# A change to a kernel

A Trainium2 kernel in raw Bass. Each change is traced through the code before it is run; then its result is given, and at the end why.

## The kernel

This version passes the check below. Parts that the changes do not touch are left out, as marked.

~~~python
from contextlib import ExitStack
import numpy as np
import concourse.bass as bass
from concourse import mybir
F32, BF16, F16, F8, I32 = (mybir.dt.float32, mybir.dt.bfloat16, mybir.dt.float16,
                           mybir.dt.float8e4, mybir.dt.int32)
ALU = mybir.AluOpType
ACT = mybir.ActivationFunctionType
AX = mybir.AxisListType
LAYERS = 12
CLEAR_BEFORE = (2, 5, 8)
B, S, D = 8, 128, 128
H, DH = 16, 8
HH = 4
HALF = 8
# ... lines 16 to 25 left out
def after(eng, sem, count):
    if not isinstance(count, int) or count > 0:
        eng.wait_ge(sem, count)
class Scope:
# ... lines 30 to 36 left out
    def sb(self, name, shape, dt=F32):
        return self.stack.enter_context(self.nc.sbuf_tensor(f"{self.name}_{name}", shape, dt))
    def ps(self, name, shape, dt=F32):
        return self.stack.enter_context(self.nc.psum_tensor(f"{self.name}_{name}", shape, dt))
    def sem(self, name):
        sem = self.nc.alloc_semaphore(f"{self.name}_{name}")
        Scope.sems.append(sem)
        return sem
def clear_semaphores(nc):
    nc.clear_and_free_semaphores(Scope.sems)
    Scope.sems.clear()
    nc.all_engine_barrier()
def inverse_root(pool, cm, var, out, eps_set, out_set, count):
    n = out.shape[1]
    pool.tensor_tensor(out, var, cm.eps[:, 0:n], ALU.add).then_inc(eps_set, 1)
# ... lines 52 to 55 left out
def bcast_mid(ap, n):
    return ap.unsqueeze(1).broadcast_to([ap.shape[0], n, ap.shape[1]])
def bcast_last(ap, n):
    return ap.unsqueeze(2).broadcast_to([ap.shape[0], ap.shape[1], n])
COLS = {
    "const": [("ident", 128), ("head4", 4), ("head16", 16), ("pre_head", 8), ("cos", 128), ("sin", 128),
              ("causal", 128), ("apart", 128), ("not_first", 1), ("minus_half", 8), ("eps", 8),
              ("sel32", 32)],
    "l0a": [("l0a_wq", 128), ("l0a_wk", 128), ("l0a_wv", 128), ("l0a_gamma", 1), ("l0a_beta", 1)],
    "l0x": [("l0x_wq", 128), ("l0x_wk", 128), ("l0x_wv", 128), ("l0x_wo", 128), ("l0x_bq", 1), ("l0x_bk", 1),
            ("l0x_bv", 1), ("l0x_bo", 128), ("gammas", 16)],
    "l1x": [(f"l1x_{n}", 128) for n in ("wq", "wk", "wv", "wo")] + [("l1x_bq", 1), ("l1x_bk", 1), ("l1x_bv", 1), ("l1x_bo", 128)],
    "l2x": [(f"l2x_{n}", 128) for n in ("wq", "wk", "wv", "wo")] + [("l2x_bq", 1), ("l2x_bk", 1), ("l2x_bv", 1), ("l2x_bo", 128)],
# ... lines 69 to 75 stand in the diff
            ("l2a_bc_w", 64), ("l2a_bc_b", 1), ("l2a_A", 32), ("l2a_Dp", 2), ("l2a_out_w", 256)],
# ... lines 77 to 84 stand in the diff
    for seg, items in COLS.items():
        first = n
        for name, k in items:
            at[name] = (n, k)
            n += k
        spans[seg] = (first, n)
    rows, m = {}, 0
    for name, k in ROWS:
        rows[name] = (m, k)
        m += k
    return at, spans, n, rows, m
class LayerNorm:
    def __init__(self, sc):
# ... lines 98 to 101 left out
        self.xn = sc.sb("ln_xn", [128, D])
# ... lines 103 to 109 left out
        self.xT_set = sc.sem("ln_xT_set")
        self.x_stored = sc.sem("ln_x_stored")
    def dve_stats(self, dve, nc, cm, y, b):
        after(dve, self.xn_set, b)
        nc.vector.tensor_tensor(self.r[:], y, cm.x[:, b, :], ALU.add).then_inc(self.y_read, 1)
        dve.wait_ge(self.y_read, b + 1)
        nc.vector.bn_stats(self.stats[:], self.r[:]).then_inc(self.step, 1)
        cm.stand_alone(dve)
        dve.wait_ge(self.step, b + 1)
        nc.vector.bn_aggr(self.mv[:], self.stats[:]).then_inc(self.var_set, 1)
    def dve_scale(self, dve, nc, cm, b):
        dve.wait_ge(self.rstd_set, b + 1)
        after(dve, self.xT_mm, b)
        after(dve, self.x_stored, b)
        nc.vector.tensor_scalar(self.xn[:], self.r[:], self.mv[:, 0:1], self.rstd[:], ALU.subtract,
                                ALU.mult).then_inc(self.xn_set, 1)
    def pe_transpose(self, nc, pe, cm, out, b):
        pe.wait_ge(self.xn_set, b + 1)
        after(pe, self.xT_set, b)
        nc.tensor.transpose(out, self.xn[:], cm.ident).then_inc(self.xT_mm, 1)
    def act_copy(self, act, nc, cm, out, b):
        act.wait_ge(self.xT_mm, b + 1)
        nc.scalar.activation(cm.xT[:, b, :], out, ACT.Copy).then_inc(self.xT_set, 1)
    def pool_store(self, pool, cm, b):
        pool.wait_ge(self.var_set, b + 1)
        inverse_root(pool, cm, self.mv[:, 1:2], self.rstd[:], self.eps_set, self.rstd_set, b + 1)
        pool.wait_ge(self.xn_set, b + 1)
        pool.tensor_copy(cm.x[:, b, :], self.xn[:]).then_inc(self.x_stored, 1)
def residual_norm(nc, cm, name, y, nT_ps):
    PART = B // 2
    with Scope(nc, name) as sc:
        r = sc.sb("r", [128, B, D])
        stats, mv, rstd = sc.sb("stats", [128, B, 6]), sc.sb("mv", [128, B, 2]), sc.sb("rstd", [128, B])
        r_set, stats_set, mv_set, eps_set, rstd_set, xn_set, xT_mm, xT_set = (
            sc.sem(n) for n in ("r_set", "stats_set", "mv_set", "eps_set", "rstd_set", "xn_set", "xT_mm", "xT_set"))
        halves = [slice(0, PART), slice(PART, B)]
        with nc.Block() as block:
            @block.vector
            def _(dve):
                for n, half in enumerate(halves):
                    nc.vector.tensor_tensor(r[:, half, :], y[:, half, :], cm.x[:, half, :], ALU.add).then_inc(r_set, 1)
# ... lines 151 to 156 left out
                for n, half in enumerate(halves):
                    dve.wait_ge(rstd_set, n + 1)
                    for b in range(half.start, half.stop):
                        nc.vector.tensor_scalar(cm.x[:, b, :], r[:, b, :], mv[:, b, 0:1], rstd[:, b:b + 1],
                                                ALU.subtract, ALU.mult).then_inc(xn_set, 1)
            @block.gpsimd
            def _(pool):
                for n, half in enumerate(halves):
                    pool.wait_ge(mv_set, PART * (n + 1))
                    inverse_root(pool, cm, mv[:, half, 1], rstd[:, half], eps_set, rstd_set, n + 1)
            @block.tensor
            def _(pe):
                for b in range(B):
                    pe.wait_ge(xn_set, b + 1)
                    nc.tensor.transpose(nT_ps[:, b, :], cm.x[:, b, :], cm.ident).then_inc(xT_mm, 1)
            @block.scalar
            def _(act):
# ... lines 174 to 180 stand in the diff
    scale = DH ** -0.5
    w = lambda n: cm.col(f"{name}_{n}")
    r = lambda n: cm.row(f"{name}_{n}")
    with Scope(nc, name) as sc:
        bankA, bankB, bankC, bankD = (sc.ps(f"bank{c}", [128, 512]) for c in "ABCD")
        scores = sc.ps("scores", [128, 2, HALF, S])
        qk_ps = bankA[:].rearrange("p (n t) -> p n t", n=4)
        v_ps, y_ps = bankC[:, 0:D], bankC[:, D:2 * D]
        oT_ps, nT_ps = bankD[:, 0:D], bankD[:, D:2 * D]
        sums_ps = bankB[:].rearrange("p (g t) -> p g t", g=HH)
        sums_q = bankB[:].rearrange("p (h e) -> p h e", e=32)
        q = sc.sb("q", [128, S])
        km = sc.sb("km", [128, HH, S])
        vsrc = sc.sb("vsrc", [128, S])
        v = sc.sb("v", [128, H, 32])
        mx = sc.sb("mx", [128, 2, HALF])
        W = S + 1 if distance else S
        prob_wide = sc.sb("prob", [128, 2, HALF, W])
        prob = prob_wide[:, :, :, 0:S]
        probT = sc.sb("probT", [128, 2, HALF, S])
        rz = sc.sb("rz", [128, H])
        sums = sc.sb("sums", [128, HH, S])
        o = sc.sb("o", [128, D])
        oT = sc.sb("oT", [128, D])
        ln = LayerNorm(sc)
        if rope:
            turned = sc.sb("turned", [128, 2, S])
        if prefix:
            pre_ps = bankA[:, 0:HALF * PRE].rearrange("p (h m) -> p h m", m=PRE)
            preT_ps = bankD[0:HALF * PRE, 2 * D:2 * D + S]
            kpre = sc.sb("kpre", [128, H, PRE])
            vpre = sc.sb("vpre", [HALF * PRE, 2, HALF, 32])
            mpre = sc.sb("mpre", [128, 2, HALF])
            ppre = sc.sb("ppre", [128, 2, HALF, PRE])
            ppreT = sc.sb("ppreT", [128, 2, S])
# ... lines 216 to 222 left out
        consts_set, zero_set = sc.sem("consts_set"), sc.sem("zero_set")
        vsrc_set = sc.sem("vsrc_set")
        qk_mm = sc.sem("qk_mm")
        qk_set = sc.sem("qk_set")
        v_mm, v_set = sc.sem("v_mm"), sc.sem("v_set")
        scores_mm = sc.sem("scores_mm")
        max_set, diff_set, prob_set = sc.sem("max_set"), sc.sem("diff_set"), sc.sem("prob_set")
        probT_mm, probT_set = sc.sem("probT_mm"), sc.sem("probT_set")
        o_mm, recip_set, o_set = sc.sem("o_mm"), sc.sem("recip_set"), sc.sem("o_set")
        sums_set, sums_mm = sc.sem("sums_set"), sc.sem("sums_mm")
        oT_mm, oT_set, y_mm = sc.sem("oT_mm"), sc.sem("oT_set"), sc.sem("y_mm")
        skip_set = sc.sem("skip_set")
        turn_set = sc.sem("turn_set")
        preT_mm, preT_set = sc.sem("preT_mm"), sc.sem("preT_set")
        dist_dve, dist_act = sc.sem("dist_dve"), sc.sem("dist_act")
        (first_set, left_set, product_set, zsum_set, inverse_set, root_set, zroot_set, coef_set, exponent_set,
         effect_set, scaled_set, max2_set, second_set) = (sc.sem(n) if distance else None for n in (
             "first_set", "left_set", "product_set", "zsum_set", "inverse_set", "root_set", "zroot_set", "coef_set",
             "exponent_set", "effect_set", "scaled_set", "max2_set", "second_set"))
        ahead_mm, aheadT_mm, aheadT_set = (sc.sem(n) if distance else None for n in
                                           ("ahead_mm", "aheadT_mm", "aheadT_set"))
        bias_mask = cm.masks[mask] if mask else None
        with nc.Block() as block:
            @block.gpsimd
            def _(pool):
                if kv == "ctx":
                    pool.wait_ge(cm.ctx_loaded, 16)
                pool.memset(v[:], 0.0).then_inc(zero_set, 1)
                pool.wait_ge(zero_set, 1)
                pool.memset(v[:, :, DH:DH + 1], 1.0).then_inc(consts_set, 1)
                pool.tensor_copy(vsrc[:], kvT[:, 0, :]).then_inc(vsrc_set, 1)
                if project:
                    cm.need(pool, name)
                    pool.tensor_tensor(cm.x[:], cm.x[:], bcast_mid(w("bo"), B), ALU.add).then_inc(skip_set, 1)
                with pool.Fori(1, B) as b:
                    pool.wait_ge(v_mm, b)
                    pool.tensor_copy(vsrc[:], kvT[:, b, :]).then_inc(vsrc_set, 1)
# ... lines 260 to 262 left out
            def _(pe):
                cm.need(pe, name)
                if kv == "ctx":
                    pe.wait_ge(cm.ctx_loaded, 16)
                def project_qk(b):
# ... lines 268 to 270 left out
                    last = nc.tensor.matmul(qk_ps[:, 0, :], w("wq"), xT[:, b, :], start=True, stop=True)
                    last = nc.tensor.matmul(qk_ps[:, 1, :], w("wk"), kvT[:, b, :], start=True, stop=True)
                    if rope:
                        nc.tensor.matmul(qk_ps[:, 2, :], w("wq2"), xT[:, b, :], start=True, stop=True)
                        last = nc.tensor.matmul(qk_ps[:, 3, :], w("wk2"), kvT[:, b, :], start=True, stop=True)
                    last.then_inc(qk_mm, 1)
                def project_v(b):
# ... lines 278 to 280 left out
                    mm = nc.tensor.matmul(v_ps, vsrc[:], w("wv"), start=True, stop=not prefix)
                    if prefix:
                        mm = nc.tensor.matmul(v_ps, cm.ones_row, r("bv"), start=False, stop=True)
                    mm.then_inc(v_mm, 1)
                def score(b, half):
                    pe.wait_ge(qk_set, b + 1)
# ... lines 287 to 289 left out
                    bank = lambda g: scores[:, half, HH * (g % 2):HH * (g % 2) + HH, :]
# ... lines 291 to 296 left out
                    for g in pair:
                        rows = slice(32 * g, 32 * g + 32)
# ... lines 299 to 308 left out
                def transpose_probs(b, half):
                    pe.wait_ge(prob_set, 2 * b + half + 1)
                    for h in range(HALF):
                        mm = nc.tensor.transpose(scores[:, half, h, :], prob[:, half, h, :], cm.ident)
                        if distance and h == HH - 1:
                            mm.then_inc(aheadT_mm, 1)
                    mm.then_inc(probT_mm, 1)
# ... lines 316 to 323 left out
                def weigh(b, half):
# ... lines 325 to 343 left out
                def transpose_sums(b):
                    pe.wait_ge(sums_set, b + 1)
                    for g in range(HH):
                        mm = nc.tensor.transpose(bankB[:, g * 128:(g + 1) * 128], sums[:, g, :], cm.ident)
                    mm.then_inc(sums_mm, 1)
                def transpose_out(b, more_prefix):
                    pe.wait_ge(o_set, b + 1)
                    after(pe, ln.xT_set, b)
                    if prefix:
                        pe.wait_ge(preT_set, 2 * b + 2 + more_prefix)
                    nc.tensor.transpose(oT_ps, o[:], cm.ident).then_inc(oT_mm, 1)
                def project_out(b, more_v):
                    pe.wait_ge(oT_set, b + 1)
                    pe.wait_ge(v_set, b + 1 + more_v)
                    after(pe, ln.y_read, b)
                    nc.tensor.matmul(y_ps, oT[:], w("wo"), start=True, stop=True).then_inc(y_mm, 1)
# ... lines 360 to 409 left out
                def copy_v(b):
                    act.wait_ge(v_mm, b + 1)
                    after(act, o_mm, 2 * b)
                    nc.scalar.activation(v[:, :, 0:DH], v_ps.rearrange("p (h e) -> p h e", e=DH),
                                         ACT.Copy).then_inc(v_set, 1)
# ... lines 415 to 430 left out
                def exponential(b, half):
                    act.wait_ge(second_set if distance else diff_set, 2 * b + half + 1)
                    if prefix:
                        nc.scalar.activation(ppre[:, half, :, :], ppre[:, half, :, :], ACT.Exp, scale=scale)
                    nc.scalar.activation(prob[:, half, :, :], prob[:, half, :, :], ACT.Exp,
                                         scale=scale).then_inc(prob_set, 1)
                def copy_sums(b):
                    act.wait_ge(o_mm, 2 * b + 2)
                    after(act, sums_mm, b)
                    nc.scalar.activation(sums[:], sums_ps, ACT.Copy).then_inc(sums_set, 1)
# ... lines 441 to 504 left out
                    nc.vector.tensor_tensor(kpre[:], bcast_mid(w("pk"), H), bcast_last(cm.col("head16"), PRE),
                                            ALU.mult).then_inc(consts_set, 1)
# ... lines 507 to 553 left out
                        nc.vector.tensor_tensor(km[:], bcast_mid(k_flat[:], HH), bcast_last(cm.col("head4"), S),
                                                ALU.mult).then_inc(qk_set, 1)
                        return
                    if bias:
                        nc.vector.tensor_scalar(q[:], qk_ps[:, 0, :], w("bq"), None, ALU.add)
# ... lines 559 to 669 left out
                    sc_k = sc.sb("k_flat", [128, S])
# ... lines 671 to 679 left out
        y_ps, nT_ps, b2_ps = sc.ps("y_ps", [128, B, D]), sc.ps("nT_ps", [128, B, S]), sc.ps("b2_ps", [128, 512])
# ... lines 681 to 686 left out
        h_mm, h_set, y_mm, y_set = sc.sem("h_mm"), sc.sem("h_set"), sc.sem("y_mm"), sc.sem("y_set")
# ... lines 688 to 691 left out
                nc.vector.tensor_copy(b2h[:], cm.row("l0f_b2")).then_inc(set_up, 1)
# ... lines 693 to 727 left out
EXPERTS, EF = 8, 64
# ... lines 729 to 735 left out
        y_ps, nT_ps = sc.ps("y_ps", [128, B, D]), sc.ps("nT_ps", [128, B, S])
# ... lines 737 to 746 left out
        rows = lambda c: slice(0, 128 if c < CH3 else EF)
# ... lines 748 to 852 left out
        y_ps, nT_ps = (proj_ps[:, n:n + 2, :].rearrange("p n (b d) -> p (n b) d", d=D) for n in (0, 2))
# ... lines 854 to 961 left out
DI, CH, ST = 256, 2, 16
# ... lines 963 to 981 left out
        zeroed, mm = sc.sem("zeroed"), sc.sem("mm")
# ... lines 983 to 994 left out
            def _(pool):
                pool.memset(xz[:], 0.0).then_inc(zeroed, 1)
                pool.memset(decay[:], 0.0).then_inc(zeroed, 1)
# ... lines 998 to 1071 left out
                    nc.tensor.matmul(y_ps, cm.ones_row, cm.row("l2a_out_b"), start=False,
                                     stop=True)
# ... lines 1074 to 1208 left out
        gb_ps, nT_ps = sc.ps("gb_ps", [128, 512]), sc.ps("nT_ps", [128, B, S])
# ... lines 1210 to 1216 left out
            def _(pool):
                cm.need(pool, "const")
                pool.wait_ge(mv_set, B)
                inverse_root(pool, cm, mv[:, :, 1], rstd[:], eps_set, rstd_set, 1)
            @block.tensor
            def _(pe):
                nc.tensor.matmul(gb_ps[:, 0:2 * D], cm.ones_row, cm.row("l1f_ln"), start=True,
                                 stop=True).then_inc(gb_mm, 1)
# ... lines 1225 to 1245 left out
J = S + MEM
TOPK = 64
QK_SCALE = 10.0
TCH = H * E1 // 128
ROWS_K = 16
# ... lines 1251 to 1258 left out
        rows = sc.sb("rows", [128, S, J])
# ... lines 1260 to 1266 left out
        v_ps = t_ps
        kT_ps = d_ps[:].rearrange("p a n -> p (a n)")
        wq, wk, wv = (sc.sb(n, [128, H * E1]) for n in ("wq", "wk", "wv"))
# ... lines 1270 to 1286 left out
            def _(sp):
                for t, name, sem in ((wq, "l1a_wq", wq_in), (wk, "l1a_wk", wk_in), (wv, "l1a_wv", wv_in)):
                    sp.dma_start(t[:], cm.A[name]).then_inc(sem, 16)
                with sp.Fori(0, B) as b:
                    sp.wait_ge(dots_act, 3 * b + 3)
                    sp.wait_ge(dots_dve, 3 * b + 3)
                    sp.dma_start(scores_dram[b].rearrange("g i j -> i g j"), dots[:]).then_inc(stored, 16)
                sp.wait_ge(stored, 16 * B)
            @block.gpsimd
            def _(pool):
                cm.need(pool, "const")
                pool.wait_ge(mem_dve, 2)
                pool.tensor_tensor(mem_norm[:], mem_norm[:], cm.minus_half[0:32, 0:2], ALU.pow).then_inc(mem_inv, 1)
# ... lines 1300 to 1440 left out
        pre, post = sc.sb("pre", [128, 128]), sc.sb("post", [128, 128])
        score, weight = sc.sb("score", [128, 2, ROWS_K * J]), sc.sb("weight", [128, 2, ROWS_K * J])
# ... lines 1443 to 1460 left out
            def _(sp):
                for k in ORDER_K:
                    r = slice(ROWS_K * k, ROWS_K * (k + 1))
                    sp.dma_start(rows[:, r, :], scores_dram.rearrange("b g i j -> (b g) i j")[:, r, :]) \
                        .then_inc(loaded_rows[k], 16)
                sp.wait_ge(mem_set, BLOCKS_K)
                sp.dma_start(mem_dram, mem_w[:]).then_inc(mem_stored, 16)
                sp.wait_ge(mem_stored, 16)
# ... lines 1469 to 1632 left out
def mixed_output(nc, cm, mem_dram, rows, v_all):
    with Scope(nc, "l1o") as sc:
        o_ps = [sc.ps(f"o_ps{n}", [128, 1024]) for n in range(2)]
        g_ps = sc.ps("g_ps", [128, 1024])
        y_ps, nT_ps = sc.ps("y_ps", [128, 512]), sc.ps("nT_ps", [128, 512])
        ln = LayerNorm(sc)
        wg, wo = sc.sb("wg", [128, H * E1]), sc.sb("wo", [128, TCH, D])
# ... lines 1640 to 1643 left out
        (w_in, mem_in, wo_set, g_mm, g_add, g_set, o_mm, og_set, y_mm) = (sc.sem(n) for n in names)
        flat = lambda z: z[:].rearrange("p c t -> p (c t)")
        chunk = lambda z, c: z[:, c * 128:(c + 1) * 128]
        with nc.Block() as block:
            @block.sync
            def _(sp):
                for t, name in ((wg, "l1a_wg"), (wo, "l1a_wo"), (mem_v, "l1a_mv")):
                    sp.dma_start(t[:], cm.A[name]).then_inc(w_in, 16)
                sp.dma_start(mem_w[:], mem_dram.rearrange("(b h) m i -> (h m) b i", b=B)).then_inc(mem_in, 16)
            @block.gpsimd
            def _(pool):
                with pool.Fori(0, B) as b:
                    ln.pool_store(pool, cm, b)
            @block.tensor
            def _(pe):
# ... lines 1659 to 1677 left out
                for b in range(B + 1):
                    if b < B:
# ... lines 1680 to 1685 left out
                        for h in range(H):
                            at = E1 * (h % 2)
                            mm = nc.tensor.matmul(chunk(o_ps[b % 2], h // 2)[at:at + E1, :],
                                                  v_all[:, b, h * E1:(h + 1) * E1], rows[:, :, b * H + h],
                                                  start=False, stop=True, skip_group_check=True,
                                                  tile_position=(0, at))
# ... lines 1692 to 1700 left out
            def _(act):
                for b in range(B):
                    act.wait_ge(g_add, b + 1)
                    nc.scalar.activation(flat(gate), flat(gate), ACT.Sigmoid).then_inc(g_set, 1)
                    if b >= 2:
                        ln.act_copy(act, nc, cm, nT_ps[:, 0:D], b - 2)
                for p in (B - 2, B - 1):
                    ln.act_copy(act, nc, cm, nT_ps[:, 0:D], p)
            @block.vector
            def _(dve):
                dve.wait_ge(w_in, 48)
                nc.vector.tensor_tensor(wo[:], wo[:], bcast_last(cm.col("l1a_hs"), D), ALU.mult).then_inc(wo_set, 1)
                def bias(b):
# ... lines 1714 to 1719 left out
                for b in range(B + 1):
                    if b < B:
                        dve.wait_ge(g_set, b + 1)
                        dve.wait_ge(o_mm, b + 1)
                        if b:
                            dve.wait_ge(y_mm, b)
# ... lines 1726 to 1728 left out
                    if b:
                        dve.wait_ge(y_mm, b)
                        ln.dve_stats(dve, nc, cm, y_ps[:, 0:D], b - 1)
                        ln.dve_scale(dve, nc, cm, b - 1)
def load_and_norm(nc, cm, load, set_masks):
    with Scope(nc, "ln_in") as sc:
# ... lines 1735 to 1739 left out
        with nc.Block() as block:
            @block.sync
            def _(sp):
                load(sp)
            @block.vector
            def _(dve):
# ... lines 1746 to 1752 left out
                for b in range(B):
                    nc.vector.tensor_scalar(xh[:, b, :], cm.x[:, b, :], mv[:, b, 0:1], rstd[:, b:b + 1],
                                            ALU.subtract, ALU.mult).then_inc(xh_set, 1)
                set_masks(dve)
            @block.gpsimd
            def _(pool):
                cm.need(pool, "const")
                pool.wait_ge(mv_set, B)
                inverse_root(pool, cm, mv[:, :, 1], rstd[:], eps_set, rstd_set, 1)
            @block.tensor
            def _(pe):
                cm.need(pe, "const")
                for b in range(B):
                    pe.wait_ge(xh_set, b + 1)
                    nc.tensor.transpose(xhT[:, b // 2, b % 2 * S:(b % 2 + 1) * S], xh[:, b, :],
                                        cm.ident).then_inc(xhT_mm, 1)
            @block.scalar
            def _(act):
                cm.need(act, "l0a")
                for b in range(0, B, 2):
                    act.wait_ge(xhT_mm, b + 2)
                    nc.scalar.activation(cm.xnT[:, b:b + 2, :], xhT[:, b // 2, 0:2 * S], ACT.Identity,
                                         scale=cm.col("l0a_gamma"), bias=cm.col("l0a_beta")).then_inc(xnT_set, 1)
def program(nc, A, out):
    at, spans, n_cols, rows, n_rows = offsets()
    with ExitStack() as ctx:
        sb = lambda name, shape, dt=F32: ctx.enter_context(nc.sbuf_tensor(name, shape, dt))
        sem = lambda name: ctx.enter_context(nc.semaphore(name))
        cm = Common()
        cm.A = A
        pack, row_pack = sb("pack", [128, n_cols]), sb("row_pack", [1, n_rows])
        cm.x, cm.xT, ctxT = (sb(n, [128, B, S]) for n in ("x_tok", "xT", "ctxT"))
# ... lines 1785 to 1787 left out
        ident_bf = sb("ident_bf", [128, 128], BF16)
        cm.ctxT, cm.pdiff, cm.ident_bf = ctxT, pdiff[:], ident_bf
        cm.col = lambda name: pack[:, at[name][0]:at[name][0] + at[name][1]]
        cm.row = lambda name: row_pack[:, rows[name][0]:rows[name][0] + rows[name][1]]
        cm.ident, cm.minus_half, cm.eps = cm.col("ident"), cm.col("minus_half"), cm.col("eps")
        cm.gammas = cm.col("gammas")
        cm.ones_row = cm.row("ones")
        cm.masks = {"causal": mask_f[:, 0, :], "ic1": mask_f[:, 1, :], "ik0": mask_f[:, 2, :]}
        cm.x_loaded, out_stored, masks_set = sem("x_loaded"), sem("out_stored"), sem("masks_set")
        masks_loaded, rows_loaded = sem("masks_loaded"), sem("rows_loaded")
        ctx_loaded, pdiff_loaded = sem("ctx_loaded"), sem("pdiff_loaded")
        cm.ctx_loaded, cm.pdiff_loaded = ctx_loaded, pdiff_loaded
        loaded = {seg: sem(f"loaded_{seg}") for seg in spans}
        def need(eng, seg):
            eng.wait_ge(loaded[seg], 16)
        def stand_alone(eng):
            eng.wait_ge(cm.x_loaded, 16)
        cm.need, cm.stand_alone = need, stand_alone
        def load(sp):
# ... lines 1807 to 1812 left out
            sp.dma_start(mask_i[:], A["masks"].rearrange("n i j -> i n j")).then_inc(masks_loaded, 16)
            sp.dma_start(row_pack[:], A["row_pack"]).then_inc(rows_loaded, 16)
            sp.dma_start(ctxT[:], A["ctxT"].rearrange("b d t -> d b t")).then_inc(ctx_loaded, 16)
# ... lines 1816 to 1820 left out
        def set_masks(dve):
            cm.need(dve, "const")
            dve.wait_ge(masks_loaded, 16)
            nc.vector.tensor_copy(ident_bf[:], cm.ident).then_inc(masks_set, 1)
            nc.vector.tensor_scalar(mask_f[:, 0, :], cm.col("causal"), NEG, None, ALU.mult).then_inc(masks_set, 1)
            nc.vector.tensor_scalar(mask_f[:, 1:3, :], mask_i[:], 0, NEG, ALU.is_equal,
                                    ALU.mult).then_inc(masks_set, 1)
            dve.wait_ge(rows_loaded, 16)
        Scope.sems.clear()
        with Scope(nc, "l0") as sc:
            cm.xnT = sc.sb("xnT", [128, B, S])
            load_and_norm(nc, cm, load, set_masks)
            attention(nc, cm, "l0a", mask="causal", project=False, src="xn")
        for layer in range(1, LAYERS):
# ... lines 1835 to 1841 stand in the diff
                mixed_attention(nc, cm)
            if layer == 4:
                attention(nc, cm, "l1x", kv="ctx", bias=True, mask="ik0")
            if layer == 5:
                chosen_tokens_ffn(nc, cm)
            if layer == 6:
                state_space(nc, cm)
            if layer == 7:
                attention(nc, cm, "l2x", kv="ctx", bias=True)
# ... lines 1851 to 1860 left out
            def _(sp):
                sp.dma_start(out.rearrange("b t d -> t b d"), cm.x[:]).then_inc(out_stored, 16)
                sp.wait_ge(out_stored, 16)
def layout(I):
    f = np.float32
    p = np.arange(128)
    at, spans, n_cols, rows, n_rows = offsets()
    freq = 1.0 / 10000.0 ** (np.arange(0, DH, 2, dtype=f) / DH)
    angle = freq.astype(f)[(p % DH) // 2][:, None] * np.arange(S, dtype=f)[None, :]
    c = {
# ... lines 1871 to 1880 left out
        "minus_half": np.full((128, 8), -0.5, f),
        "sel32": (p[:, None] % 32 == np.arange(32)).astype(f),
    }
    w = np.asarray(I["L0_attn_w_qkv"])
    c |= {"l0a_wq": w[0:128].T, "l0a_wk": w[128:256].T, "l0a_wv": w[256:384].T,
          "l0a_gamma": I["L0_attn_gamma"][:, None], "l0a_beta": I["L0_attn_beta"][:, None]}
    r = {"ones": np.ones((1, 128), f)}
    def plain(name, full, wq, wk, wv, wo, bq, bk, bv, bo, turn):
        t = (lambda a: a.T) if turn else (lambda a: a)
        for key, n in (("wq", wq), ("wk", wk), ("wv", wv), ("wo", wo)):
# ... lines 1891 to 1900 stand in the diff
    plain("l1x", "L1_xattn", "Wq", "Wk", "Wv", "Wo", "bq", "bk", "bv", "bo", True)
    plain("l2x", "L2_xattn", "w_q", "w_k", "w_v", "w_o", "b_q", "b_k", "b_v", "b_o", True)
    plain("l3a", "L3_attn", "Wq", "Wk", "Wv", "Wo", "bq", "bk", "bv", "bo", False)
    for n in ("q", "k"):
        c[f"l3a_w{n}2"] = c[f"l3a_w{n}"][:, p ^ 1]
        c[f"l3a_b{n}2"] = c[f"l3a_b{n}"][p ^ 1]
    plain("l3x", "L3_xattn", "Wq", "Wk", "Wv", "Wo", "bq", "bk", "bv", "bo", False)
    c["l3x_pk"] = np.asarray(I["L3_xattn_prefix_k"]).transpose(0, 2, 1).reshape(128, PRE)
    pv = np.asarray(I["L3_xattn_prefix_v"]).reshape(2, HALF * PRE, DH)
    for half in range(2):
# ... lines 1911 to 1916 stand in the diff
        pack[0:c[name].shape[0], a:a + k] = c[name].reshape(c[name].shape[0], k)
    row_pack = np.zeros((1, n_rows), f)
    for name, (a, k) in rows.items():
        row_pack[:, a:a + k] = r[name]
    mem_v = np.zeros((H, MEM, H, E1), f)
    for h in range(H):
        mem_v[h, :, h, :] = np.asarray(I["L1_attn_mem_v"])[h]
    return {"l1a_wq": np.asarray(I["L1_attn_Wq"]), "l1a_wk": np.asarray(I["L1_attn_Wk"]),
            "l1a_wv": np.asarray(I["L1_attn_Wv"]), "l1a_wg": np.asarray(I["L1_attn_Wg"]),
# ... lines 1926 to 1973 left out
~~~

## The check

Each version is built for the chip and then run in the instruction-level simulator with its race detector on. The run must end, and the outputs must be finite and agree with the reference within bounds. A version can fail by a data race, a semaphore race, a deadlock, NaN or inf, wrong values, a read of memory that it has not written, or a refusal by the build. The simulator fills memory that was never written with NaN and refuses most reads of bytes that still belong to an earlier tile. The race detector takes semaphore waits and drains, with what follows from them, as order. Queue order serves between TensorE's matmuls and transposes, except in the row-tile case below; on another engine it does not order a compute instruction's write after an earlier compute instruction's read, whatever the distance. It also counts as data races, when nothing orders them, two engines on one PSUM bank and 32-partition quadrant, reads included; two matmuls from different row tiles of one tiling mode into one bank and quadrant; and two Pool instructions in which different Q7 cores both read or both write the same 16 partitions, the cores being counted from each operand's start partition. A wait on an engine's compute instruction covers its earlier compute instructions. Most reads of SBUF or PSUM bytes last written under another tensor's name are refused, padding included.

## Change 1, to the kernel above

~~~diff
--- before.py
+++ after.py
@@ -69,7 +69,8 @@
     "l3a": [(f"l3a_{n}", 128) for n in ("wq", "wk", "wv", "wo", "wq2", "wk2")]
            + [(f"l3a_{n}", 1) for n in ("bq", "bk", "bq2", "bk2", "bv")] + [("l3a_bo", 128)],
     "l3x": [(f"l3x_{n}", 128) for n in ("wq", "wk", "wv", "wo")]
-           + [("l3x_bq", 1), ("l3x_bk", 1), ("l3x_bo", 128), ("l3x_pk", 10), ("l3x_pv0", 32), ("l3x_pv1", 32)],
+           + [("l3x_bq", 1), ("l3x_bk", 1), ("l3x_bo", 128), ("l3x_pk", 10), ("l3x_pv0", 32), ("l3x_pv1", 32),
+              ("l3x_bv", 1), ("l3x_bv0", 32), ("l3x_bv1", 32)],
     "l0f": [("l0f_w1", 512), ("l0f_w2", 512), ("l0f_b1", 4)],
     "l1a": [("l1a_pre", 128), ("l1a_post", 128), ("same_batch", 128), ("l1a_hs", 8), ("l1a_bg", 8), ("l1a_mk", 128)],
     "l2a": [("l2a_in_w", 512), ("l2a_in_b", 4), ("l2a_conv", 10), ("l2a_dt_w", 512), ("l2a_dt_b", 2),
@@ -77,8 +78,7 @@
     "l2f": [("l2f_w", 1152)],
     "l3f": [("l3f_w1", 512), ("l3f_ws1r", 72), ("l3f_w2", 512), ("l3f_ws2", 128)],
 }
-ROWS = [("l0f_b2", 128), ("l2a_out_b", 128), ("l1f_ln", 256), ("ones", 128),
-        ("l3x_bv", 128)]
+ROWS = [("l0f_b2", 128), ("l2a_out_b", 128), ("l1f_ln", 256), ("ones", 128)]
 PRE = 10
 def offsets():
     at, spans, n = {}, {}, 0
@@ -174,7 +174,346 @@
                 for n, half in enumerate(halves):
                     act.wait_ge(xT_mm, PART * (n + 1))
                     nc.scalar.activation(cm.xT[:, half, :], nT_ps[:, half, :], ACT.Copy).then_inc(xT_set, 1)
-def attention(nc, cm, name, kv="x", bias=False, mask=None, project=True, rope=False,
+def attention(nc, cm, name, kv="x", bias=False, mask=None, project=True, rope=False, prefix=False, src="x"):
+    xT = cm.xnT if src == "xn" else cm.xT
+    kvT = cm.ctxT if kv == "ctx" else xT
+    scale = DH ** -0.5
+    steps = 5 if prefix else 4
+    w = lambda n: cm.col(f"{name}_{n}")
+    with Scope(nc, name) as sc:
+        qk_bank, sums_bank, row_bank, turn_bank = (sc.ps(n, [128, 512]) for n in ("qk_ps", "sums_ps", "row_ps", "turn_ps"))
+        scores = sc.ps("scores", [128, 2, HALF, S])
+        qk_ps = qk_bank[:].rearrange("p (n t) -> p n t", n=4)
+        sums_ps = sums_bank[:].rearrange("p (g t) -> p g t", g=HH)
+        sums_q = sums_bank[:].rearrange("p (h e) -> p h e", e=32)
+        v_ps, y_ps, oT_ps, nT_ps = (row_bank[:, n * D:(n + 1) * D] for n in range(4))
+        turn_ps = turn_bank[:].rearrange("p (h t) -> p h t", h=HH)
+        q = [sc.sb(f"q{n}", [128, S]) for n in range(2)]
+        km = [sc.sb(f"km{n}", [128, HH, S]) for n in range(2)]
+        v = [sc.sb(f"v{n}", [128, H, 32]) for n in range(2)]
+        prob = [sc.sb(f"prob{n}", [128, 2, HALF, S]) for n in range(2)]
+        probT = [sc.sb(f"probT{n}", [128, 2, HALF, S]) for n in range(2)]
+        mx = sc.sb("mx", [128, 2, HALF])
+        rz = sc.sb("rz", [128, H])
+        sums = sc.sb("sums", [128, HH, S])
+        o = sc.sb("o", [128, D])
+        oT = sc.sb("oT", [128, D])
+        ln = LayerNorm(sc)
+        if rope:
+            turned = sc.sb("turned", [128, 2, S])
+            k_flat = sc.sb("k_flat", [128, S])
+        if prefix:
+            pre_ps = qk_bank[:, 2 * S:2 * S + H * PRE].rearrange("p (h m) -> p h m", m=PRE)
+            kpre = sc.sb("kpre", [128, H, PRE])
+            vown = sc.sb("vown", [HALF * PRE, 2, 32])
+            vpre = sc.sb("vpre", [HALF * PRE, 2, HALF, 32])
+            pre = sc.sb("pre", [128, H, PRE])
+            mpre = sc.sb("mpre", [128, H])
+            ppre = [sc.sb(f"ppre{n}", [128, 2, HALF, PRE]) for n in range(2)]
+            ppreT = [sc.sb(f"ppreT{n}", [HALF * PRE, 2, S]) for n in range(2)]
+        (zero_set, consts_set, skip_set, qk_mm, qk_set, turn_set, v_mm, v_set, scores_mm, max_set, diff_set, prob_set,
+         turn_mm, turn_copied, weigh_mm, sums_set, sums_mm, recip_set, o_set, oT_mm, oT_set, y_mm) = (
+            sc.sem(n) for n in ("zero_set", "consts_set", "skip_set", "qk_mm", "qk_set", "turn_set", "v_mm", "v_set",
+                                "scores_mm", "max_set", "diff_set", "prob_set", "turn_mm", "turn_copied", "weigh_mm",
+                                "sums_set", "sums_mm", "recip_set", "o_set", "oT_mm", "oT_set", "y_mm"))
+        if prefix:
+            vown_set, pre_key_set, pre_value_set, pre_mm, pre_copied, pre_max, pre_diff, pre_set = (
+                sc.sem(n) for n in ("vown_set", "pre_key_set", "pre_value_set", "pre_mm", "pre_copied", "pre_max", "pre_diff", "pre_set"))
+        bias_mask = cm.masks[mask] if mask else None
+        inside = lambda b: 0 <= b < B
+        def turn(b, half, part):
+            if half and prefix:
+                return steps * b + 3 + part
+            return steps * b + 2 * half + part
+        pre_turn = lambda b: steps * b + 2
+        with nc.Block() as block:
+            @block.gpsimd
+            def _(pool):
+                for n in range(2):
+                    pool.memset(v[n][:], 0.0).then_inc(zero_set, 1)
+                for n in range(2):
+                    pool.wait_ge(zero_set, n + 1)
+                    pool.memset(v[n][:, :, DH:DH + 1], 1.0).then_inc(consts_set, 1)
+                if project:
+                    cm.need(pool, name)
+                    pool.tensor_tensor(cm.x[:], cm.x[:], bcast_mid(w("bo"), B), ALU.add).then_inc(skip_set, 1)
+                for b in range(B):
+                    ln.pool_store(pool, cm, b)
+            @block.tensor
+            def _(pe):
+                cm.need(pe, name)
+                if kv == "ctx":
+                    pe.wait_ge(cm.ctx_loaded, 16)
+                def project_qk(b):
+                    after(pe, qk_set, b)
+                    if prefix:
+                        after(pe, pre_copied, b - 1)
+                    nc.tensor.matmul(qk_ps[:, 0, :], w("wq"), xT[:, b, :], start=True, stop=True)
+                    mm = nc.tensor.matmul(qk_ps[:, 1, :], w("wk"), kvT[:, b, :], start=True, stop=True)
+                    if rope:
+                        nc.tensor.matmul(qk_ps[:, 2, :], w("wq2"), xT[:, b, :], start=True, stop=True)
+                        mm = nc.tensor.matmul(qk_ps[:, 3, :], w("wk2"), kvT[:, b, :], start=True, stop=True)
+                    mm.then_inc(qk_mm, 1)
+                def score(b):
+                    pe.wait_ge(qk_set, b + 1)
+                    after(pe, diff_set, 2 * b)
+                    bank = lambda g: scores[:, g // 2, HH * (g % 2):HH * (g % 2) + HH, :]
+                    if bias_mask is not None:
+                        for g in range(HH):
+                            nc.tensor.matmul(bank(g), cm.ident_bf[:], bcast_mid(bias_mask, HH), start=True, stop=False)
+                    for g in range(HH):
+                        rows = slice(32 * g, 32 * g + 32)
+                        mm = nc.tensor.matmul(bank(g), q[b % 2][rows, :], km[b % 2][rows, :, :],
+                                              start=bias_mask is None, stop=True)
+                        if g % 2:
+                            mm.then_inc(scores_mm, 1)
+                def score_prefix(b):
+                    if prefix:
+                        pe.wait_ge(pre_key_set, 1)
+                        pe.wait_ge(qk_set, min(b + 2, B))
+                        nc.tensor.matmul(pre_ps, q[b % 2][:], kpre[:], start=True, stop=True).then_inc(pre_mm, 1)
+                def transpose_probs(b, half, part):
+                    pe.wait_ge(prob_set, 2 * b + half + 1)
+                    after(pe, turn_copied, turn(b, half, part))
+                    for n in range(HH):
+                        mm = nc.tensor.transpose(turn_ps[:, n, :], prob[b % 2][:, half, HH * part + n, :], cm.ident)
+                    mm.then_inc(turn_mm, 1)
+                def transpose_prefix(b):
+                    if prefix:
+                        pe.wait_ge(pre_set, b + 1)
+                        pe.wait_ge(turn_copied, pre_turn(b))
+                        for half in range(2):
+                            mm = nc.tensor.transpose(turn_ps[0:HALF * PRE, half, :],
+                                                     ppre[b % 2][:, half, :, :].rearrange("p h m -> p (h m)"), cm.ident)
+                        mm.then_inc(turn_mm, 1)
+                def project_v(b):
+                    after(pe, ln.xT_set, b - 2)
+                    nc.tensor.matmul(v_ps, kvT[:, b, :], w("wv"), start=True, stop=True).then_inc(v_mm, 1)
+                def weigh(b, half):
+                    if half == 0:
+                        pe.wait_ge(v_set, b + 1)
+                        after(pe, o_set, b)
+                    pe.wait_ge(turn_copied, turn(b, half, 1) + 1)
+                    if prefix:
+                        pe.wait_ge(turn_copied, pre_turn(b) + 1)
+                        pe.wait_ge(pre_value_set, 2)
+                        for g in range(2):
+                            nc.tensor.matmul(sums_ps[:, 2 * half + g, :],
+                                             vpre[:, half, HH * g:HH * g + HH, :].rearrange("p h e -> p (h e)"),
+                                             ppreT[b % 2][:, half, :], start=half == 0 and g == 0, stop=False,
+                                             skip_group_check=True)
+                    for h in range(HALF):
+                        at = 32 * (h % HH)
+                        mm = nc.tensor.matmul(sums_ps[at:at + 32, 2 * half + h // HH, :], v[b % 2][:, HALF * half + h, :],
+                                              probT[b % 2][:, half, h, :], start=not prefix, stop=True,
+                                              skip_group_check=prefix, tile_position=(0, at))
+                    mm.then_inc(weigh_mm, 1)
+                def transpose_sums(b):
+                    pe.wait_ge(sums_set, b + 1)
+                    for g in range(HH):
+                        mm = nc.tensor.transpose(sums_bank[:, g * 128:(g + 1) * 128], sums[:, g, :], cm.ident)
+                    mm.then_inc(sums_mm, 1)
+                def transpose_out(b):
+                    if project:
+                        pe.wait_ge(o_set, b + 1)
+                        pe.wait_ge(v_set, min(b + 3, B))
+                        after(pe, ln.xT_set, b)
+                        nc.tensor.transpose(oT_ps, o[:], cm.ident).then_inc(oT_mm, 1)
+                def project_out(b):
+                    if project:
+                        pe.wait_ge(oT_set, b + 1)
+                        nc.tensor.matmul(y_ps, oT[:], w("wo"), start=True, stop=True).then_inc(y_mm, 1)
+                def transpose_norm(b):
+                    pe.wait_ge(v_set, min(b + 3, B))
+                    ln.pe_transpose(nc, pe, cm, nT_ps, b)
+                pe.wait_ge(consts_set, 2)
+                project_qk(0)
+                for now in range(-1, B + 2):
+                    if inside(now + 1):
+                        score(now + 1)
+                        if now < 0:
+                            project_qk(1)
+                        score_prefix(now + 1)
+                    if inside(now):
+                        transpose_probs(now, 0, 1)
+                    if inside(now - 1):
+                        transpose_sums(now - 1)
+                    if inside(now - 2):
+                        transpose_norm(now - 2)
+                    if inside(now):
+                        transpose_prefix(now)
+                        transpose_probs(now, 1, 0)
+                    if inside(now + 1):
+                        project_v(now + 1)
+                    if inside(now + 3):
+                        project_qk(now + 3)
+                    if inside(now):
+                        transpose_probs(now, 1, 1)
+                    if inside(now - 1):
+                        transpose_out(now - 1)
+                    if inside(now):
+                        weigh(now, 0)
+                    if inside(now + 1):
+                        transpose_probs(now + 1, 0, 0)
+                    if inside(now - 1):
+                        project_out(now - 1)
+                    if inside(now):
+                        weigh(now, 1)
+            @block.scalar
+            def _(act):
+                cm.need(act, name)
+                def copy_probT(b, half, part):
+                    act.wait_ge(turn_mm, turn(b, half, part) + 1)
+                    after(act, weigh_mm, 2 * (b - 2) + half + 1)
+                    nc.scalar.activation(probT[b % 2][:, half, HH * part:HH * part + HH, :], turn_ps,
+                                         ACT.Copy).then_inc(turn_copied, 1)
+                def copy_prefix(b):
+                    if prefix:
+                        act.wait_ge(turn_mm, pre_turn(b) + 1)
+                        after(act, weigh_mm, 2 * (b - 1))
+                        nc.scalar.activation(ppreT[b % 2][:], turn_ps[0:HALF * PRE, 0:2, :],
+                                             ACT.Copy).then_inc(turn_copied, 1)
+                def exponential(b, half):
+                    act.wait_ge(diff_set, 2 * b + half + 1)
+                    nc.scalar.activation(prob[b % 2][:, half, :, :], prob[b % 2][:, half, :, :], ACT.Exp,
+                                         scale=scale).then_inc(prob_set, 1)
+                def exponential_prefix(b):
+                    if prefix:
+                        act.wait_ge(pre_diff, b + 1)
+                        nc.scalar.activation(ppre[b % 2][:], ppre[b % 2][:], ACT.Exp, scale=scale).then_inc(pre_set, 1)
+                def copy_v(b):
+                    act.wait_ge(v_mm, b + 1)
+                    act.wait_ge(consts_set, 2)
+                    after(act, weigh_mm, 2 * (b - 1))
+                    nc.scalar.activation(v[b % 2][:, :, 0:DH], v_ps.rearrange("p (h e) -> p h e", e=DH),
+                                         ACT.Copy).then_inc(v_set, 1)
+                def copy_sums(b):
+                    act.wait_ge(weigh_mm, 2 * b + 2)
+                    after(act, sums_mm, b)
+                    nc.scalar.activation(sums[:], sums_ps, ACT.Copy).then_inc(sums_set, 1)
+                def copy_out(b):
+                    if project:
+                        act.wait_ge(oT_mm, b + 1)
+                        nc.scalar.activation(oT[:], oT_ps, ACT.Identity, bias=w("bv")).then_inc(oT_set, 1)
+                for now in range(-1, B + 2):
+                    if inside(now):
+                        copy_probT(now, 0, 0)
+                        exponential(now, 1)
+                        exponential_prefix(now)
+                        copy_probT(now, 0, 1)
+                    if inside(now - 2):
+                        ln.act_copy(act, nc, cm, nT_ps, now - 2)
+                    if inside(now):
+                        copy_prefix(now)
+                        copy_probT(now, 1, 0)
+                    if inside(now + 1):
+                        copy_v(now + 1)
+                        exponential(now + 1, 0)
+                    if inside(now):
+                        copy_probT(now, 1, 1)
+                    if inside(now - 1):
+                        copy_out(now - 1)
+                    if inside(now):
+                        copy_sums(now)
+            @block.vector
+            def _(dve):
+                cm.need(dve, name)
+                if prefix:
+                    nc.vector.tensor_tensor(kpre[:], bcast_mid(w("pk"), H), bcast_last(cm.col("head16"), PRE),
+                                            ALU.mult).then_inc(pre_key_set, 1)
+                    for half in range(2):
+                        nc.vector.tensor_tensor(vown[:, half, :], w(f"pv{half}")[0:HALF * PRE, :],
+                                                w(f"bv{half}")[0:HALF * PRE, :], ALU.subtract).then_inc(vown_set, 1)
+                    for half in range(2):
+                        dve.wait_ge(vown_set, half + 1)
+                        nc.vector.tensor_tensor(vpre[:, half, :, :], bcast_mid(vown[:, half, :], HALF),
+                                                bcast_last(cm.col("pre_head")[0:HALF * PRE, :], 32),
+                                                ALU.mult).then_inc(pre_value_set, 1)
+                def copy_qk(b):
+                    dve.wait_ge(qk_mm, b + 1)
+                    after(dve, scores_mm, 2 * (b - 1))
+                    if prefix:
+                        after(dve, pre_mm, b - 1)
+                    if rope:
+                        for n, bn in ((0, "bq"), (1, "bk")):
+                            nc.vector.scalar_tensor_tensor(
+                                out=turned[:, 0, :], in0=qk_ps[:, n, :], scalar=w(bn), in1=cm.col("cos"),
+                                op0=ALU.add, op1=ALU.mult).then_inc(turn_set, 1)
+                            nc.vector.scalar_tensor_tensor(
+                                out=turned[:, 1, :], in0=qk_ps[:, 2 + n, :], scalar=w(bn + "2"),
+                                in1=cm.col("sin"), op0=ALU.add, op1=ALU.mult).then_inc(turn_set, 1)
+                            dve.wait_ge(turn_set, 6 * b + 3 * n + 2)
+                            nc.vector.tensor_tensor((k_flat if n else q[b % 2])[:], turned[:, 0, :], turned[:, 1, :],
+                                                    ALU.add).then_inc(turn_set, 1)
+                            dve.wait_ge(turn_set, 6 * b + 3 * n + 3)
+                        nc.vector.tensor_tensor(km[b % 2][:], bcast_mid(k_flat[:], HH),
+                                                bcast_last(cm.col("head4"), S), ALU.mult).then_inc(qk_set, 1)
+                    elif bias:
+                        nc.vector.tensor_scalar(q[b % 2][:], qk_ps[:, 0, :], w("bq"), None, ALU.add)
+                        nc.vector.scalar_tensor_tensor(
+                            out=km[b % 2][:], in0=bcast_mid(qk_ps[:, 1, :], HH), scalar=w("bk"),
+                            in1=bcast_last(cm.col("head4"), S), op0=ALU.add, op1=ALU.mult).then_inc(qk_set, 1)
+                    else:
+                        nc.vector.tensor_copy(q[b % 2][:], qk_ps[:, 0, :])
+                        nc.vector.tensor_tensor(km[b % 2][:], bcast_mid(qk_ps[:, 1, :], HH),
+                                                bcast_last(cm.col("head4"), S), ALU.mult).then_inc(qk_set, 1)
+                def prefix_maximum(b):
+                    if prefix:
+                        dve.wait_ge(pre_mm, b + 1)
+                        after(dve, pre_diff, b)
+                        nc.vector.tensor_copy(pre[:], pre_ps).then_inc(pre_copied, 1)
+                        dve.wait_ge(pre_copied, b + 1)
+                        nc.vector.tensor_reduce(mpre[:], pre[:], AX.X, ALU.max).then_inc(pre_max, 1)
+                def maximum(b, half):
+                    s, m = scores[:, half, :, :], mx[:, half, :]
+                    per = 2 if prefix else 1
+                    dve.wait_ge(scores_mm, 2 * b + half + 1)
+                    nc.vector.tensor_reduce(m, s, AX.X, ALU.max).then_inc(max_set, 1)
+                    dve.wait_ge(max_set, per * (2 * b + half) + 1)
+                    if prefix:
+                        dve.wait_ge(pre_max, b + 1)
+                        nc.vector.tensor_tensor(m, m, mpre[:, HALF * half:HALF * half + HALF], ALU.max) \
+                            .then_inc(max_set, 1)
+                        dve.wait_ge(max_set, per * (2 * b + half) + 2)
+                    after(dve, turn_mm, turn(b - 2, half, 1) + 1)
+                    nc.vector.tensor_tensor(prob[b % 2][:, half, :, :], s, bcast_last(m, S),
+                                            ALU.subtract).then_inc(diff_set, 1)
+                def prefix_difference(b):
+                    if prefix:
+                        after(dve, turn_mm, pre_turn(b - 2) + 1)
+                        nc.vector.tensor_tensor(ppre[b % 2][:].rearrange("p a h m -> p (a h) m"), pre[:],
+                                                bcast_last(mx[:].rearrange("p a h -> p (a h)"), PRE),
+                                                ALU.subtract).then_inc(pre_diff, 1)
+                def divide(b):
+                    dve.wait_ge(sums_mm, b + 1)
+                    nc.vector.reciprocal(rz[:], sums_q[:, :, DH]).then_inc(recip_set, 1)
+                    dve.wait_ge(recip_set, b + 1)
+                    if project:
+                        after(dve, oT_mm, b)
+                    nc.vector.tensor_tensor(o[:].rearrange("p (h e) -> p h e", e=DH), sums_q[:, :, 0:DH],
+                                            bcast_last(rz[:], DH), ALU.mult).then_inc(o_set, 1)
+                def statistics(b):
+                    dve.wait_ge(y_mm if project else o_set, b + 1)
+                    if project and b == 0:
+                        dve.wait_ge(skip_set, 1)
+                    ln.dve_stats(dve, nc, cm, y_ps if project else o[:], b)
+                copy_qk(0)
+                for now in range(-1, B + 2):
+                    if inside(now - 2):
+                        statistics(now - 2)
+                    if inside(now + 2):
+                        copy_qk(now + 2)
+                    if inside(now - 2):
+                        ln.dve_scale(dve, nc, cm, now - 2)
+                    if inside(now + 1):
+                        prefix_maximum(now + 1)
+                        maximum(now + 1, 0)
+                    if inside(now - 1):
+                        divide(now - 1)
+                    if inside(now + 1):
+                        maximum(now + 1, 1)
+                        prefix_difference(now + 1)
+def distance_attention(nc, cm, name, kv="x", bias=False, mask=None, project=True, rope=False,
               prefix=False, distance=False, src="x"):
     xT = cm.xnT if src == "xn" else cm.xT
     kvT = cm.ctxT if kv == "ctx" else xT
@@ -1835,7 +2174,7 @@
             if layer in CLEAR_BEFORE:
                 clear_semaphores(nc)
             if layer == 1:
-                attention(nc, cm, "l0x", kv="ctx", bias=True, mask="ic1", distance=True)
+                distance_attention(nc, cm, "l0x", kv="ctx", bias=True, mask="ic1", distance=True)
             if layer == 2:
                 quantized_ffn(nc, cm)
             if layer == 3:
@@ -1891,10 +2230,7 @@
             c[f"{name}_{key}"] = t(np.asarray(I[f"{full}_{n}"]))
         for key, n in (("bq", bq), ("bk", bk)):
             c[f"{name}_{key}"] = np.asarray(I[f"{full}_{n}"])[:, None]
-        if name == "l3x":
-            r[f"{name}_bv"] = np.asarray(I[f"{full}_{bv}"])[None, :]
-        else:
-            c[f"{name}_bv"] = np.asarray(I[f"{full}_{bv}"])[:, None]
+        c[f"{name}_bv"] = np.asarray(I[f"{full}_{bv}"])[:, None]
         c[f"{name}_bo"] = np.broadcast_to(np.asarray(I[f"{full}_{bo}"])[None, :], (128, D))
     plain("l0x", "L0_xattn", "Wk", "Wk", "Wv", "Wo", "bk", "bk", "bv", "bo", True)
     c["gammas"] = np.broadcast_to(np.asarray(I["L0_xattn_gammas"]).reshape(1, H), (128, H))
@@ -1911,6 +2247,9 @@
         a = np.zeros((128, 32), f)
         a[0:HALF * PRE, 0:DH], a[0:HALF * PRE, DH] = pv[half], 1
         c[f"l3x_pv{half}"] = a
+        a = np.zeros((128, 32), f)
+        a[0:HALF * PRE, 0:DH] = np.repeat(np.asarray(I["L3_xattn_bv"]).reshape(2, HALF, DH)[half], PRE, axis=0)
+        c[f"l3x_bv{half}"] = a
     layout_more(I, c, r)
     pack = np.zeros((128, n_cols), f)
     for name, (a, k) in at.items():
~~~

### Trace

1. The hunks, in order.
- `COLS["l3x"]` gains `l3x_bv` (1), `l3x_bv0` and `l3x_bv1` (32 each).
- `ROWS` loses `l3x_bv`.
- A new unrolled `attention` has four single banks, 4-bank `scores`, paired q/km/v/prob/probT/ppre/ppreT, and new semaphores. The old body becomes `distance_attention`.
- Layer 1 calls `distance_attention`.
- `layout` makes `l3x_bv` a column and fills `l3x_bv0/1`.

2. Names and space. All four remaining `ROWS` names are independent of the removed `r` entry. Only the prefix path of `distance_attention` still asks for `r("bv")`, and the printed layer 1 call does not take it. The constants grow by 65 columns (260 B), and the row pack shrinks by 512 B. The paired buffers total roughly 46 KiB, against a visible base near 70 KiB. PSUM is 4 + 4 = 8 banks. The l3x scope has 30 semaphores besides LayerNorm's, against 27 before, while l3a drops to 22.

3. Is the bias algebra right? `vown = pv - bv` has 8 value columns plus a 1 in column 8, since bv is 0 there. After division, `copy_out` adds `w("bv")` per partition of oT, where partition = feature. Own part plus prefix part gives (P·v + Q·(pv−bv))/(P+Q) + bv, the intended result. `np.repeat(..., PRE, axis=0)` gives 80 rows in (h m) order, matching `"p h m -> p (h m)"`. The values agree.

4. The turn bank. PE order is (b,0,0), (b,0,1), prefix, (b,1,0), (b,1,1), numbered 5b+0..4 with prefix and 4b+0..3 without. ACT copies in that same order. Each transpose waits for `turn_copied` equal to its own index, so the prior read is over. Prefix at b=3: `pre_turn` = 17, and (3,1,0) waits 18. No PE/ACT overlap remains.

5. The row bank holds v, y, oT and nT, read by ACT and DVE. Could `project_v(1)` at now=0 overwrite v while `copy_v(0)` reads it? It has no direct wait (`xT_set`, -1). But `transpose_probs(0,0,0)` at now=-1 waits `prob_set` 1, and `exponential(0,0)` stands after `copy_v(0)` on ACT. A wait covers earlier instructions, so it is ordered. `project_v(2)` has `prob_set` 3 likewise.
Middle, now=4: `transpose_norm(2)` waits `v_set` 5 and `xn_set` 3, so `copy_v(4)` and the DVE read of y(2) are over. `project_v(5)` waits `xT_set` 3. `transpose_out(3)` waits `v_set` 6 and `xT_set` 3. `project_out(3)` waits `oT_set` 4. DVE reads y after `y_mm`, and the next ACT access needs `xT_mm`, behind `xn_set`; ACT and DVE never read together.
Last: now=8 has `transpose_norm(6)`, then `transpose_out(7)` waits `xT_set` 7. Now=9 has `transpose_norm(7)` behind `xn_set` 8. In l0a, without out projection, `transpose_norm` and `project_v` still alternate through `v_set` and `xT_set`.

6. The qk bank also holds `pre_ps`, columns 256..415. `project_qk(b)` waits `qk_set` b and `pre_copied` b-1. `score_prefix(b)` waits `qk_set` min(b+2, 8), which includes the copy of the product issued just before. What protects `score_prefix(7)`, since no `project_qk(8)` exists to wait for `pre_copied` 7? `score(7)` waits `diff_set` 14, made by `maximum(6,1)`, after `prefix_maximum(6)` on DVE. The copy is covered.

7. The sums bank. `weigh(b,0)` waits `o_set` b, so `divide(b-1)` has finished; `transpose_sums` waits `sums_set`, and `copy_sums` waits `weigh_mm` 2b+2. With prefix only half 0, g 0 has start. The Trainium skill's PSUM page says this clears the bits of the whole bank on the quadrants written, here all four as M=128. The next three prefix products overwrite their columns and set bits, and the per-head products add. Transposed leftovers from item b-1 are therefore overwritten. Column tiles at 0/32/64/96 share row tile 0. Without prefix each product starts and stops alone.

8. Scores. `score(b)` waits `diff_set` 2b, so both halves were read. Row tiles 32g write four different banks. `scores_mm` is raised at g=1 and g=3, matching halves 0 and 1, heads 4g..4g+3. The line defining the mask's dtype is left out.

9. Reused SBUF on DVE, where queue order does not protect a write after a read.
- q/km: `scores_mm` 2(b-1) covers `score(b-2)`, and `pre_mm` b-1 covers `score_prefix(b-2)`.
- k_flat: `project_qk(b)` waited `qk_set` b, and DVE waits `qk_mm` b+1, so the earlier km read is over.
- mx without prefix: `scores_mm` follows PE's `diff_set` 2b. With prefix, `pre_diff` b covers the extra reader.
- pre and mpre: `pre_diff` b and the `max_set` waits cover their readers.
- prob: `turn_mm` is 6b-style only for rope; that figure belongs to `turn_set`. For prob the target is turn(b-2,half,1)+1, which at b=2, prefix, is 2 for half 0 and 5 for half 1.
- o: `oT_mm` b with projection; in l0a `y_read` b is waited for in `dve_stats` before `divide`.

10. Reused SBUF elsewhere. probT waits `weigh_mm` 2(b-2)+half+1; v and ppreT wait 2(b-1), covering both weighs of b-2. v is zeroed and its ones written before `consts_set` 2, so columns 9..31 are defined. ppreT and vpre have 80 partitions and are read over 80. Pool's `skip_set` precedes the DVE read of cm.x, and that leads to `xn_set`, before `pool_store`. LayerNorm's own buffers keep `xn_set`, `xT_mm` and `x_stored`; lines 52 to 55 are left out. cm.xT item b is rewritten only after `xT_mm`, later on PE than its projections.

11. Deadlock, at now=3 with prefix. PE `score(4)` needs diffs of item 3 from DVE trip 2. `score_prefix(4)` needs `copy_qk(5)`, after `statistics(1)`, whose `y_mm` 2 came in PE trip 2. `copy_qk(5)` needs `qk_mm` 6, also PE trip 2. ACT `exponential(3,1)` needs an old diff. `copy_v(4)` needs `project_v(4)`, behind `act_copy(1)`, already passed. `exponential(4,0)` needs `maximum(4,0)`, before `divide(2)`. `copy_out(2)` then follows `transpose_out(2)`, and `copy_sums(3)` follows `weigh(3,1)`. No cycle. At now=-1 the extra `project_qk(1)` feeds `copy_qk(1)`, so `score_prefix(0)` can pass `qk_set` 2. At the end `min(b+3, B)` and `min(b+2, B)` cap targets at 8, all reached.

12. Forecast. No printed fault was found. The riskiest access is `score_prefix(7)` over the DVE read of the prior prefix scores, closed by `after(pe, diff_set, 2 * b)` in `score`. The shared row bank is next, closed by `v_set`, `xn_set` and `xT_set`. Residual doubt is in the left-out layer calls and builder checks. The version should pass.

Verdict before the run: it passes the check (chance of passing: 86 in 100).

### Result

The version passed the check. It also gave the right result on a Trainium2 chip.

## Why change 1 passed

A near version failed with a semaphore race:

~~~text
SemaphoreRace: PE (I-11052) waits for semaphore $175 l3x_consts_set >= 2, which can be met by DVE (I-11994) (incremented it to 1), DVE (I-11998) (incremented it to 2) and also by DVE (I-11994) (incremented it to 1), DVE (I-11998) (incremented it to 2), DVE (I-12000) (incremented it to 4): on hardware the wait may pass after either.
~~~

From that version to this one:

~~~diff
--- before.py
+++ after.py
@@ -218,6 +218,6 @@
                                 "sums_set", "sums_mm", "recip_set", "o_set", "oT_mm", "oT_set", "y_mm"))
         if prefix:
-            vown_set, pre_mm, pre_copied, pre_max, pre_diff, pre_set = (
-                sc.sem(n) for n in ("vown_set", "pre_mm", "pre_copied", "pre_max", "pre_diff", "pre_set"))
+            vown_set, pre_key_set, pre_value_set, pre_mm, pre_copied, pre_max, pre_diff, pre_set = (
+                sc.sem(n) for n in ("vown_set", "pre_key_set", "pre_value_set", "pre_mm", "pre_copied", "pre_max", "pre_diff", "pre_set"))
         bias_mask = cm.masks[mask] if mask else None
         inside = lambda b: 0 <= b < B
@@ -270,5 +270,5 @@
                 def score_prefix(b):
                     if prefix:
-                        pe.wait_ge(consts_set, 5)
+                        pe.wait_ge(pre_key_set, 1)
                         pe.wait_ge(qk_set, min(b + 2, B))
                         nc.tensor.matmul(pre_ps, q[b % 2][:], kpre[:], start=True, stop=True).then_inc(pre_mm, 1)
@@ -297,4 +297,5 @@
                     if prefix:
                         pe.wait_ge(turn_copied, pre_turn(b) + 1)
+                        pe.wait_ge(pre_value_set, 2)
                         for g in range(2):
                             nc.tensor.matmul(sums_ps[:, 2 * half + g, :],
@@ -420,5 +421,5 @@
                 if prefix:
                     nc.vector.tensor_tensor(kpre[:], bcast_mid(w("pk"), H), bcast_last(cm.col("head16"), PRE),
-                                            ALU.mult).then_inc(consts_set, 1)
+                                            ALU.mult).then_inc(pre_key_set, 1)
                     for half in range(2):
                         nc.vector.tensor_tensor(vown[:, half, :], w(f"pv{half}")[0:HALF * PRE, :],
@@ -428,5 +429,5 @@
                         nc.vector.tensor_tensor(vpre[:, half, :, :], bcast_mid(vown[:, half, :], HALF),
                                                 bcast_last(cm.col("pre_head")[0:HALF * PRE, :], 32),
-                                                ALU.mult).then_inc(consts_set, 1)
+                                                ALU.mult).then_inc(pre_value_set, 1)
                 def copy_qk(b):
                     dve.wait_ge(qk_mm, b + 1)
~~~

The easiest place to break is the start-up count. `pe.wait_ge(consts_set, 2)` and `act.wait_ge(consts_set, 2)` in `copy_v` must mean that both `v[n]` buffers hold their zeros and ones. Here only Pool raises `consts_set`, once per buffer, so 2 has one meaning. DVE's prefix constants have their own counts: `.then_inc(pre_key_set, 1)` for kpre, met by `pe.wait_ge(pre_key_set, 1)`, and `.then_inc(pre_value_set, 1)` twice for vpre, met by `pe.wait_ge(pre_value_set, 2)` in `weigh`.

In the near version kpre and both vpre writes also raised `consts_set`, five increments in all. PE's wait for 5 was unambiguous. The message shows PE (I-11052) waiting for 2 while DVE's I-11994 and I-11998 alone bring it to 2. These are likely kpre and vpre half 0, and I-12000 vpre half 1. The wait could then pass with Pool's memsets unfinished. The rule, for equal increments none of which an earlier wait already covers, is that an increment which a wait does not count must be ordered after that wait or after the increments that it counts.

The trace in hindsight. The forecast was right, but no step tested the place the near run exposes. Step 10 came closest, with `v` written "before `consts_set` 2", and never asked who else raises that semaphore; `pre_key_set` and `pre_value_set` go unmentioned.

Step 2 is false in "roughly 46 KiB": q 1, km 4, v 4, prob 16, probT 16, ppre 1.25 and ppreT 2 give 44.25 KiB. Its base "near 70 KiB" rests partly on left-out lines. The counts of steps 4 to 11 recount correctly, among them `diff_set` 14 before `score_prefix(7)`. Step 9's "`turn_mm` is 6b-style only for rope" is wrong as worded, since only `turn_set` counts by six per item, as its next clause says; the targets it then gives for `prob` are right.

Steps 8 and 10 leaned on left-out lines for the mask dtype and `inverse_root`; the pass settles those doubts, the left-out layer calls and the builder checks.

To carry over. When set-up work on two engines is counted for other engines' waits, list every increment of each semaphore and check that each increment which a wait below the total does not count is ordered after that wait or after the increments that it counts; otherwise wait for the total, or give each engine's set-up its own semaphore.
